# A change to a kernel

A Trainium2 kernel in raw Bass. Each change is traced through the code before it is run; then its result is given, and at the end why.

## The inputs

The reference program's inputs, by name, type and shape:

~~~text
L0_attn_x: float32 [8, 512, 128]
L0_attn_q_w: float32 [128, 128]
L0_attn_q_b: float32 [128]
L0_attn_k_w: float32 [128, 128]
L0_attn_k_b: float32 [128]
L0_attn_v_w: float32 [128, 128]
L0_attn_v_b: float32 [128]
L0_attn_conv_w: float32 [128, 1, 3]
L0_attn_conv_b: float32 [128]
L0_attn_out_w: float32 [128, 128]
L0_attn_out_b: float32 [128]
L0_ffn_Wg: float32 [128, 8]
L0_ffn_W1: float32 [8, 128, 512]
L0_ffn_b1: float32 [8, 512]
L0_ffn_W2: float32 [8, 512, 128]
L0_ffn_b2: float32 [8, 128]
L1_attn_qkv_w: float32 [384, 128]
L1_attn_qkv_b: float32 [384]
L1_attn_out_w: float32 [128, 128]
L1_attn_out_b: float32 [128]
L1_ffn_ln1_w: float32 [128]
L1_ffn_ln1_b: float32 [128]
L1_ffn_q_w: float32 [128, 128]
L1_ffn_q_b: float32 [128]
L1_ffn_k_w: float32 [128, 128]
L1_ffn_k_b: float32 [128]
L1_ffn_v_w: float32 [128, 128]
L1_ffn_v_b: float32 [128]
L1_ffn_o_w: float32 [128, 128]
L1_ffn_o_b: float32 [128]
L1_ffn_ln2_w: float32 [128]
L1_ffn_ln2_b: float32 [128]
L1_ffn_router_w: float32 [128, 16]
L1_ffn_fc1_w: float32 [16, 128, 512]
L1_ffn_fc1_b: float32 [16, 512]
L1_ffn_fc2_w: float32 [16, 512, 128]
L1_ffn_fc2_b: float32 [16, 128]
~~~

## The kernel

This version passes the check below. Parts that the changes do not touch are left out, as marked.

~~~python
from contextlib import ExitStack
import concourse.bass as bass
from concourse import mybir
P = 128
F32 = mybir.dt.float32
BF16 = mybir.dt.bfloat16
I32 = mybir.dt.int32
ALU = mybir.AluOpType
ACT = mybir.ActivationFunctionType
AX = mybir.AxisListType
B, S, C = 8, 512, 128
T = B * S
NT = T // P
TB = S // P
H, D = 16, 8
G = 4
HG = H // G
SCORE_SCALE = float(D) ** -0.5
EPS = 1e-5
MASKED = -1e30
FH = 512
FC = FH // P
Q_PARTS = (0, 0, 1, 0, 2, 1)
K_PARTS = (0, 1, 0, 2, 0, 1)
NPROD = len(Q_PARTS)
ROWS = NPROD * D
HALF = P // 2
MROW = ROWS
KMAX = ROWS
KSC = MROW + 3
WRITES = NPROD
SC_BANK = 0
MX_BANK = 3
RING = 3
O_BANK = 6
MISC = 7
GT_BANKS, GL_BANK = (0, 6), 1
XT_BANK, H_BANK, YT_BANK, Y_BANK = 0, 2, 6, 7
INV_BANK = YT_BANK
RING_E = 4
class Signal:
    def __init__(self, handle):
        self.h, self.base = handle, 0
    def at(self, n):
        return self.h, n + self.base
def broadcast_rows(ap, n):
    return ap.unsqueeze(1).to_broadcast([P, n, ap.shape[1]])
def broadcast_last(ap, n):
    return ap.unsqueeze(2).to_broadcast([P, ap.shape[1], n])
def statistics(nc, k, dve, src, twice):
    s, half = k.sig, C // 2
    def tiles(b):
        for t in range(TB):
            ins = nc.vector.bn_stats(k.st[:, bass.ds(b * (TB * 6) + t * 6, 6)], src[:, bass.ds(b * S + t * P, P)])
        ins.then_inc(s.ln_stats.h, 1)
    tiles(0)
    with dve.Fori(1, B, 1) as b:
        tiles(b)
    dve.wait_ge(*s.ln_stats.at(B))
    st = k.st[:, :].rearrange("p (t n) -> p t n", n=6)
    mean, dev, both = k.mean[:, :], k.dev[:, :], k.rstd[:, :]
    nc.vector.tensor_tensor(mean, st[:, :, 1], st[:, :, 4], ALU.add)
    nc.vector.tensor_tensor(dev, st[:, :, 1], st[:, :, 4], ALU.subtract)
    nc.vector.tensor_tensor(both, st[:, :, 2], st[:, :, 5], ALU.add).then_inc(s.ln_step.h, 1)
    dve.wait_ge(*s.ln_step.at(1))
    nc.vector.tensor_scalar(mean, mean, 0.5, None, ALU.mult)
    nc.vector.tensor_tensor(dev, dev, dev, ALU.mult).then_inc(s.ln_step.h, 1)
    dve.wait_ge(*s.ln_step.at(2))
    nc.vector.scalar_tensor_tensor(dev, dev, half / 2.0, both, ALU.mult, ALU.add).then_inc(s.ln_var.h, 1)
    dve.wait_ge(*s.ln_std.at(1))
    nc.vector.reciprocal(k.rstd[:, :], k.std[:, :]).then_inc(s.ln_rstd.h, 1)
    dve.wait_ge(*s.ln_rstd.at(1))
    if twice:
        nc.vector.tensor_tensor(dev, dev, k.rstd[:, :], ALU.mult).then_inc(s.ln_step.h, 1)
        dve.wait_ge(*s.ln_step.at(3))
        nc.vector.tensor_tensor(dev, dev, k.rstd[:, :], ALU.mult).then_inc(s.ln_var.h, 1)
        dve.wait_ge(*s.ln_std.at(2))
        nc.vector.reciprocal(k.rstd2[:, :], k.std[:, :]).then_inc(s.ln_step.h, 1)
        dve.wait_ge(*s.ln_step.at(4))
        nc.vector.tensor_tensor(k.rstd2[:, :], k.rstd2[:, :], k.rstd[:, :], ALU.mult).then_inc(s.ln_rstd.h, 1)
        dve.wait_ge(*s.ln_rstd.at(2))
def deviations(nc, k, act, twice):
    s = k.sig
    for n in range(1 + twice):
        act.wait_ge(*s.ln_var.at(n + 1))
        nc.scalar.activation(k.std[:, :], k.dev[:, :], ACT.Sqrt, bias=k.eps[:, 0:1], scale=1.0 / C).then_inc(s.ln_std.h, 1)
def normalise(nc, k, src, b, scale, dst):
    for t in range(TB):
        ins = nc.vector.tensor_scalar(dst(t), src[:, bass.ds(b * S + t * P, P)], k.mean[:, bass.ds(b * TB + t, 1)],
                                      scale[:, bass.ds(b * TB + t, 1)], ALU.subtract, ALU.mult)
    return ins
def attention(nc, k, w, src, dst, causal, twice=False):
    s, PS = k.sig, k.PS
    conv = w.conv_w is not None
    nk = S // 2 if conv else S
    KB = nk // P
    U = 4 * B
    if causal:
        chunks = ([(0, (h,), 512) for h in (0, 1, 2, 3)] + [(1, (h,), 384) for h in (0, 1, 2, 3)]
                  + [(kb, heads, S - kb * P) for kb in (2, 3) for heads in ((0, 2), (1, 3))])
        maxes = ([(3, (h,), 512) for h in (1, 0, 3, 2)] + [(2, (h,), 384) for h in (1, 0, 3, 2)]
                 + [(qb, heads, (qb + 1) * P) for qb in (1, 0) for heads in ((1, 3), (0, 2))])
        when = {"value_p": 2, "max_T": 2, "o_out": 2, "nm": 2, "o_T": 5, "value0": 8, "x_T": 8, "k": 8, "ctx_T": 8,
                "q": 11, "v": 11, "out": 11, "value1": 11}
        early, late = ((0,), (1,)), (2, 3)
    else:
        chunks = [(kb, (h,), 512) for kb in range(KB) for h in (0, 1, 2, 3)]
        maxes = [(qb, heads, nk) for qb in range(TB) for heads in ((1, 3), (0, 2))]
        when = {"value_p": 2, "max_T": 2, "o_out": 2, "nm": 2, "o_T": 4, "x_T": 5, "k": 5, "ctx_T": 5, "value0": 6,
                "q": 7, "v": 7, "out": 7}
        early, late = ((0,),), (1,)
    NCH, NMX = len(chunks), len(maxes)
    at = [sum(len(c[1]) * c[2] for c in chunks[:i]) for i in range(NCH)]
    last_of = [max(i for i in range(NCH) if chunks[i][0] == kb) for kb in range(KB)]
    def before(u, i, n):
        if i >= RING:
            return u * n + i - RING + 1
        return (u - 1) * n + max(j for j in range(n) if j % RING == i) + 1
    def order(u):
        b, g = u // G, u % G
        events = [("value_p", u - 1), ("o_out", u - 1), ("o_T", u - 1)] if u else []
        if u + 1 < U:
            events += [("max_T", u + 1), ("nm", u + 1)]
        if g == 0 and b + 1 < B:
            events += [("v", b + 1)]
        if g == 0 and b:
            events += [("ctx_T", b - 1)]
        if g == 1 and b:
            events += [("out", b - 1)]
        if g == 2 and b + 2 < B:
            events += [("x_T", b + 2), ("q", b + 2)]
        if g == 3 and b + 2 < B:
            events += [("k", b + 2)]
        events += [(f"value{i}", u) for i in range(len(early))]
        plan = []
        for i in range(NCH):
            plan.append(("score", i))
            if u + 2 < U:
                plan.append(("max", i))
            plan += [(name, n) for name, n in events if when[name] == i]
        return plan
    ENTRY = ("x_T", "q", "k")
    with nc.Block() as block:
        @block.tensor
        def _(pe):
            misc = [None]
            def take_misc():
                if misc[0] is not None:
                    pe.wait_ge(*misc[0][0].at(misc[0][1]))
            def mask(bank, col, half, table, widths):
                for j, (lo, hi) in enumerate(widths):
                    mm = pe.matmul(PS[:, bank, col + lo:col + hi], k.identh[half * HALF:(half + 1) * HALF, j, :],
                                   table[half * HALF:(half + 1) * HALF, j, lo:hi], start=False, stop=(j == 1))
                return mm
            def max_tile(u, t):
                b, g = u // G, u % G
                qb, heads, n = maxes[t]
                half, bank = heads[0] % 2, MX_BANK + t % RING
                if t == 0:
                    pe.wait_ge(*s.qk_landed[g].at(64 * (b + 1)))
                if before(u, t, NMX) > 0:
                    pe.wait_ge(*s.max_taken.at(before(u, t, NMX)))
                rows = slice(half * HALF, half * HALF + KMAX)
                for i, h in enumerate(heads):
                    mm = pe.matmul(PS[:, bank, i * n:(i + 1) * n], k.qa[rows, b % 2, g, h // 2, qb * P:(qb + 1) * P],
                                   k.ka[rows, b % 2, g, h // 2, 0:n], start=True, stop=not causal)
                    if causal:
                        mm = mask(bank, (i + 1) * n - P, half, k.mask_q, ((0, P), (HALF, P)))
                mm.then_inc(s.max_full.h, 1)
            def max_transpose(u):
                pe.wait_ge(*s.max_taken.at((u + 1) * NMX))
                take_misc()
                pe.transpose(PS[0:16, MISC, 0:P], k.mx[:, u % 2, :], k.ident[:, :]).then_inc(s.mT_full.h, 1)
                misc[0] = (s.mT_free, u + 1)
            def project(name, b):
                if name == "x_T":
                    pe.wait_ge(*s.xa_ready.at(b + 1))
                    take_misc()
                    for t in range(TB):
                        mm = pe.transpose(PS[:, MISC, t * P:(t + 1) * P], k.xa[:, t, :], k.ident[:, :])
                    mm.then_inc(s.xT_full.h, 1)
                    misc[0] = (s.xT_free, b + 1)
                if name == "q":
                    pe.wait_ge(*s.xT_free.at(b + 1))
                    take_misc()
                    pe.matmul(PS[:, MISC, :], w.wq, k.xnT[:, 1:S + 1], start=True, stop=True).then_inc(s.q_full.h, 1)
                    misc[0] = (s.q_free, b + 1)
                kv = k.xdT if conv else k.xnT[:, 1:S + 1]
                if name == "k":
                    if conv:
                        pe.wait_ge(*s.xd_ready.at(b + 1))
                    take_misc()
                    pe.matmul(PS[:, MISC, 0:nk], w.wk, kv[:, 0:nk], start=True, stop=True).then_inc(s.k_full.h, 1)
                    misc[0] = (s.k_free, b + 1)
                if name == "v":
                    take_misc()
                    for t in range(KB):
                        mm = pe.matmul(PS[:, MISC, t * P:(t + 1) * P], kv[:, t * P:(t + 1) * P], w.wv,
                                       start=True, stop=True)
                    mm.then_inc(s.v_full.h, 1)
                    misc[0] = (s.v_free, b + 1)
            def values(u, kb):
                g = u % G
                if kb == 0:
                    pe.wait_ge(*s.vs_ready.at(u + 1))
                    if u >= 1:
                        pe.wait_ge(*s.o_free.at(u))
                pe.wait_ge(*s.pt_ready.at(u * NCH + last_of[kb] + 1))
                q0 = kb * P if causal else 0
                for c, (kk, heads, n) in enumerate(chunks):
                    if kk != kb:
                        continue
                    for i, h in enumerate(heads):
                        mm = pe.matmul(PS[32 * h:32 * h + 32, O_BANK, q0:S], k.vs[:, g, kb, h, :],
                                       k.pt[:, u % 2, at[c] + i * n:at[c] + (i + 1) * n],
                                       start=(kb == 0), stop=(kb == KB - 1))
                if kb == KB - 1:
                    mm.then_inc(s.pv_done.h, 1)
            def tail(name, n):
                if name == "o_T":
                    pe.wait_ge(*s.o_free.at(n + 1))
                    take_misc()
                    for q in range(TB):
                        mm = pe.transpose(PS[:, MISC, q * P:(q + 1) * P], k.osb[:, q * P:(q + 1) * P], k.ident[:, :])
                    mm.then_inc(s.oT_full.h, 1)
                    misc[0] = (s.oT_free, n + 1)
                if name == "ctx_T":
                    pe.wait_ge(*s.oT_free.at(4 * n + 4))
                    take_misc()
                    for q in range(TB):
                        mm = pe.transpose(PS[:, MISC, q * P:(q + 1) * P], k.ctx[:, q, :], k.ident[:, :])
                    mm.then_inc(s.cT_full.h, 1)
                    misc[0] = (s.cT_free, n + 1)
                if name == "out":
                    pe.wait_ge(*s.cT_free.at(n + 1))
                    take_misc()
                    for q in range(TB):
                        mm = pe.matmul(PS[:, MISC, q * P:(q + 1) * P], k.ctxT[:, q * P:(q + 1) * P], w.wo,
# ... lines 239 to 291 left out
        def _(act):
            def chunk(u, c):
                kb, heads, n = chunks[c]
                act.wait_ge(*s.sc_full.at(u * NCH + c + 1))
                if c == 0 and u >= 2:
                    act.wait_ge(*s.pv_done.at(u - 1))
                nc.scalar.activation(k.pt[:, u % 2, at[c]:at[c] + len(heads) * n],
                                     PS[:, SC_BANK + c % RING, 0:len(heads) * n], ACT.Exp,
                                     scale=SCORE_SCALE).then_inc(s.pt_ready.h, 1)
            def copy(name, n):
                if name == "x_T":
                    act.wait_ge(*s.xT_full.at(n + 1))
                    if n >= 1:
                        act.wait_ge(*s.v_full.at(n - 1) if n >= 2 else s.v_full.at(1))
                        act.wait_ge(*s.k_full.at(n))
                        if conv:
                            act.wait_ge(*s.xd_ready.at(n))
                    if w.ln_w is not None:
                        nc.scalar.activation(k.xnT[:, 1:S + 1], PS[:, MISC, :], ACT.Identity, scale=w.ln_w,
                                             bias=w.ln_b).then_inc(s.xT_free.h, 1)
# ... lines 312 to 353 left out
        def _(dve):
            def norm(b):
                if b >= 1:
                    dve.wait_ge(*s.xT_full.at(b))
                if twice:
                    normalise(nc, k, src, b, k.rstd, lambda t: dst[:, bass.ds(b * S + t * P, P)])
                normalise(nc, k, src, b, k.rstd2 if twice else k.rstd, lambda t: k.xa[:, t, :]).then_inc(s.xa_ready.h, 1)
            def convolve(b):
                dve.wait_ge(*s.xT_free.at(b + 1))
# ... lines 363 to 367 left out
                nc.vector.tensor_scalar(k.cv[:, 0, :], tap(1), w.conv_w[:, 1:2], w.conv_b,
                                        ALU.mult, ALU.add).then_inc(s.cv_step.h, 1)
                dve.wait_ge(*s.cv_step.at(2 * b + 1))
                nc.vector.scalar_tensor_tensor(k.cv[:, 1, :], tap(0), w.conv_w[:, 0:1], k.cv[:, 0, :],
                                               ALU.mult, ALU.add).then_inc(s.cv_step.h, 1)
                dve.wait_ge(*s.cv_step.at(2 * b + 2))
                nc.vector.scalar_tensor_tensor(k.xdT, tap(2), w.conv_w[:, 2:3], k.cv[:, 1, :],
                                               ALU.mult, ALU.add).then_inc(s.xd_ready.h, 1)
            def value_rows(b):
                dve.wait_ge(*s.v_full.at(b + 1))
                if b >= 1:
                    dve.wait_ge(*s.vs_ready.at(4 * b))
                nc.vector.tensor_copy(k.vst[:, 0:KB, :], PS[:, MISC, 0:KB * P].rearrange("p (t c) -> p t c", c=P))\
                    .then_inc(s.v_free.h, 1)
            def max_tile(u, t):
                qb, heads, n = maxes[t]
                dve.wait_ge(*s.max_full.at(u * NMX + t + 1))
                if t == 0 and u >= 2:
                    dve.wait_ge(*s.mT_full.at(u - 1))
                out = k.mx[:, u % 2, :].rearrange("p (f s q) -> p f s q", f=2, q=TB)[:, heads[0] % 2,
                                                                                  heads[0] // 2:heads[-1] // 2 + 1, qb]
                nc.vector.tensor_reduce(out, PS[:, MX_BANK + t % RING, 0:len(heads) * n]
                                        .rearrange("p (h n) -> p h n", n=n), AX.X, ALU.max).then_inc(s.max_taken.h, 1)
            def tail(name, n):
                if name == "o_T":
                    b, g = n // G, n % G
                    dve.wait_ge(*s.oT_full.at(n + 1))
                    o_T = PS[:, MISC, :].rearrange("p (q h c) -> p q h c", q=TB, h=HG)
                    nc.vector.reciprocal(k.rec[:, :, :], o_T[:, :, :, D]).then_inc(s.rec_done.h, 1)
                    dve.wait_ge(*s.rec_done.at(n + 1))
                    if g == 0 and b >= 1:
                        dve.wait_ge(*s.cT_full.at(b))
                    nc.vector.tensor_tensor(k.ctx[:, :, g * 32:g * 32 + 32].rearrange("p q (h d) -> p q h d", h=HG),
                                            o_T[:, :, :, 0:D], k.rec[:, :, :].unsqueeze(3).to_broadcast([P, TB, HG, D]),
                                            ALU.mult).then_inc(s.oT_free.h, 1)
                if name == "out":
                    dve.wait_ge(*s.out_full.at(n + 1))
# ... lines 405 to 444 left out
        def _(pool):
# ... lines 446 to 461 left out
            def spread(b, g):
                if g == 0:
                    pool.wait_ge(*s.v_free.at(b + 1))
                if b >= 1:
                    pool.wait_ge(*s.pv_done.at(4 * b - 3 + g))
                pool.tensor_copy(k.vs[:, g, 0:KB, :, 0:D], k.vst[:, 0:KB, g * 32:g * 32 + 32]
                                 .rearrange("p t (h d) -> p t h d", h=HG)).then_inc(s.vs_ready.h, 1)
# ... lines 469 to 482 left out
            def norm(b):
                pool.wait_ge(*s.xT_full.at(b))
                scale = k.rstd2 if twice else k.rstd
                for t in range(TB):
                    n = b * TB + t
                    if twice:
                        pool.tensor_scalar(dst[:, n * P:(n + 1) * P], src[:, n * P:(n + 1) * P], k.mean[:, n:n + 1],
                                           k.rstd[:, n:n + 1], ALU.subtract, ALU.mult)
                    ins = pool.tensor_scalar(k.xa[:, t, :], src[:, n * P:(n + 1) * P], k.mean[:, n:n + 1],
                                             scale[:, n:n + 1], ALU.subtract, ALU.mult)
                ins.then_inc(s.xa_ready.h, 1)
            def add_bias(b):
                pool.wait_ge(*s.xa_ready.at(b + 1))
                base = (dst if twice else src)[:, b * S:(b + 1) * S].rearrange("p (t c) -> p t c", c=C)
                pool.tensor_tensor(base, base, broadcast_rows(w.ob, TB), ALU.add).then_inc(s.ob_added.h, 1)
# ... lines 498 to 523 left out
        def _(sp):
            def write_parts(b, side):
                parts, n, scratch = ((Q_PARTS, S, k.q_dram), (K_PARTS, nk, k.k_dram))[side]
                ready, written = ((s.qp_ready, s.q_written), (s.kp_ready, s.k_written))[side]
                if b >= 2:
                    for g in range(G):
                        sp.wait_ge(*s.qk_landed[g].at(64 * (b - 1)))
                sp.wait_ge(*ready.at(b + 1))
                for r, part in enumerate(parts):
                    sp.dma_start(scratch[b % 2, r, :, :, 0:n].rearrange("d h t -> h d t"),
                                 k.parts[:, side, part, 0:n]).then_inc(written.h, 16)
            def load(b, g):
                if b >= 2:
                    sp.wait_ge(*s.sc_full.at((4 * (b - 2) + g + 1) * NCH))
                for arr, scratch, written, n in ((k.qa, k.q_dram, s.q_written, S), (k.ka, k.k_dram, s.k_written, nk)):
                    sp.wait_ge(*written.at(16 * WRITES * (b + 1)))
                    for half in range(2):
                        heads = scratch[b % 2, :, :, g * HG:(g + 1) * HG, 0:n].rearrange("r d (s f) t -> (r d) f s t", f=2)
                        sp.dma_start(arr[half * HALF:half * HALF + ROWS, b % 2, g, :, 0:n],
                                     heads[:, half, :, :]).then_inc(s.qk_landed[g].h, 16)
            def put_max(u):
                b, g = u // G, u % G
                sp.wait_ge(*s.nm_ready.at(u + 1))
                for j in range(3):
                    row = MROW + j
                    sp.dma_start(k.qa[row:row + HALF + 1:HALF, b % 2, g, :, :].rearrange("f s (q t) -> f (s q) t", t=P),
                                 k.nm[:, u % 2, j, :]).then_inc(s.m_landed[g].h, 16)
            for side in range(2):
                write_parts(0, side)
            load(0, 0)
            load(0, 1)
            put_max(0)
            load(0, 2)
            load(0, 3)
            write_parts(1, 0)
            for u in range(U):
                b, g = u // G, u % G
                if g == 0 and b + 1 < B:
                    write_parts(b + 1, 1)
                if u + 1 < U:
                    put_max(u + 1)
                if g < 2 and b + 1 < B:
                    load(b + 1, 2 * g)
                    load(b + 1, 2 * g + 1)
                if g == 3 and b + 2 < B:
                    write_parts(b + 2, 0)
    counts = {
        s.ln_stats: B, s.ln_step: 2 + 2 * twice, s.ln_var: 1 + twice, s.ln_std: 1 + twice,
        s.ln_rstd: 1 + twice, s.xa_ready: B, s.ob_added: B, s.xT_full: B, s.xT_free: B, s.q_full: B,
        s.q_free: B, s.k_full: B, s.k_free: B, s.v_full: B, s.v_free: B, s.cT_full: B, s.cT_free: B,
        s.out_full: B, s.res_done: B, s.max_full: U * NMX, s.max_taken: U * NMX,
# ... lines 575 to 584 left out
def moe(nc, k, w, src, dst, E, capacity, gate_scale, renorm, src_scale):
    s, PS = k.sig, k.PS
    ST = capacity // P
    NE = NT * E
    PAIRS = E // 2
    TILES = E * ST
    TP = 8
    GELU = ACT.Gelu_apprx_tanh if w.gelu_tanh else ACT.Gelu
    NG = NT // TB
    def over_e(ap):
        return ap.unsqueeze(2).to_broadcast([P, NT, E])
    AHEAD = RING_E - 1
    with nc.Block() as block:
        @block.tensor
        def _(pe):
            def rows_transposed(i):
                pe.wait_ge(*s.gx_ready.at(i + 1))
                if i >= 2:
                    pe.wait_ge(*s.gT_free.at(i - 1))
                for t in range(TB):
                    at = (i * TB + t) * P
                    mm = pe.transpose(PS[:, GT_BANKS[i % 2], t * P:(t + 1) * P], k.xn[:, at:at + P], k.ident[:, :])
                mm.then_inc(s.gT_full.h, 1)
            def route(i):
                pe.wait_ge(*s.gT_free.at(i + 1))
                if i >= 1:
                    pe.wait_ge(*s.gl_free.at(i))
                for t in range(TB):
                    mm = pe.matmul(PS[:, GL_BANK, t * E:(t + 1) * E], k.xnT[:, 1 + t * P:1 + (t + 1) * P], w.wg,
                                   start=True, stop=True)
                mm.then_inc(s.gl_full.h, 1)
# ... lines 616 to 625 left out
            def occupants(c, i, first=False, last=False):
                for n in range(TP):
                    t = i * TP + n
                    mm = pe.matmul(PS[:, INV_BANK, 0:2 * TILES], k.at_rank[:, c, bass.ds(t * P, P)],
                                   k.in_tile[:, c, bass.ds(t * (2 * TILES), 2 * TILES)],
                                   start=first and n == 0, stop=last and n == TP - 1)
                return mm
# ... lines 633 to 640 left out
            def rows_T(e):
                par, ring = e % 2, e % RING_E
                pe.wait_ge(*s.xe_landed[ring].at(16 * ST * (e // RING_E + 1)))
                if e >= 2:
                    pe.wait_ge(*s.eT_free.at(e - 1))
                for t in range(ST):
                    mm = pe.transpose(PS[:, XT_BANK + par, t * P:(t + 1) * P], k.xe[ring][:, t, :], k.ident[:, :])
                mm.then_inc(s.eT_full.h, 1)
            def hidden(e):
                par = e % 2
                pe.wait_ge(*s.eT_free.at(e + 1))
                pe.wait_ge(*s.w1_landed[par].at(16 * (e // 2 + 1)))
                for f in range(FC):
                    if e >= 1:
                        pe.wait_ge(*s.act_done.at(e * FC - FC + f + 1))
                    pe.matmul(PS[:, H_BANK + f, 0:capacity], k.w1[:, par, f * P:(f + 1) * P],
                              k.xeT[:, par, 0:capacity], start=True, stop=True).then_inc(s.h_full.h, 1)
# ... lines 658 to 667 left out
            def rows_back(e):
                pe.wait_ge(*s.yT_free.at(e + 1))
                if e >= 1:
                    pe.wait_ge(*s.y_ready.at(e))
                for t in range(ST):
                    mm = pe.transpose(PS[:, Y_BANK, t * P:(t + 1) * P], k.yT[:, e % 2, t * P:(t + 1) * P], k.ident[:, :])
                mm.then_inc(s.y_full.h, 1)
# ... lines 675 to 684 left out
        def _(act):
            def route(i):
                act.wait_ge(*s.gT_full.at(i + 1))
                nc.scalar.activation(k.xnT[:, 1:S + 1], PS[:, GT_BANKS[i % 2], :], ACT.Copy).then_inc(s.gT_free.h, 1)
                act.wait_ge(*s.gl_full.at(i + 1))
                nc.scalar.activation(k.logits[:, i * (TB * E):(i + 1) * (TB * E)], PS[:, GL_BANK, 0:TB * E],
                                     ACT.Copy).then_inc(s.gl_free.h, 1)
            deviations(nc, k, act, False)
            for i in range(NG):
                route(i)
            act.wait_ge(*s.diff_ready.at(1))
            nc.scalar.activation(k.ra[:, 0:NE], k.ra[:, 0:NE], ACT.Exp).then_inc(s.exp_ready.h, 1)
            act.wait_ge(*s.diff_ready.at(2))
            nc.scalar.activation(k.rv[:, 6, :], k.rv[:, 6, :], ACT.Exp).then_inc(s.exp_ready.h, 1)
            for e in range(E):
                for f in range(FC):
                    act.wait_ge(*s.h_full.at(e * FC + f + 1))
                    if f == 0 and e >= 2:
                        act.wait_ge(*s.yT_full.at(e - 1))
                    nc.scalar.activation(k.hT[:, e % 2, f, 0:capacity], PS[:, H_BANK + f, 0:capacity], GELU,
                                         bias=w.b1[:, e * FC + f:e * FC + f + 1]).then_inc(s.act_done.h, 1)
        @block.vector
        def _(dve):
            affine = w.ln_w is not None
            def norm(i):
                rows = lambda t: k.xn[:, bass.ds(i * S + t * P, P)]
                ins = normalise(nc, k, src, i, k.rstd, rows)
                if affine:
                    four = k.xn[:, bass.ds(i * S, S)].rearrange("p (t c) -> p t c", c=C)
                    ins.then_inc(s.ga_step.h, 1)
                    dve.wait_ge(*s.ga_step.at(2 * i + 1))
                    nc.vector.tensor_tensor(four, four, broadcast_rows(w.ln_w, TB), ALU.mult).then_inc(s.ga_step.h, 1)
                    dve.wait_ge(*s.ga_step.at(2 * i + 2))
                    ins = nc.vector.tensor_tensor(four, four, broadcast_rows(w.ln_b, TB), ALU.add)
                ins.then_inc(s.gx_ready.h, 1)
# ... lines 720 to 725 left out
            def link(ins):
                ins.then_inc(s.rt_step.h, 1)
                steps[0] += 1
                dve.wait_ge(*s.rt_step.at(steps[0]))
# ... lines 730 to 734 left out
            TOP, LAST = (0, 1), (2, 3)
            def choose(c, values):
                link(red(v(TOP[c]), values, AX.X, ALU.max))
                link(tt(rb, values, over_e(v(TOP[c])), ALU.is_equal))
                link(tt(rb, rb, broadcast_rows(w.down, NT), ALU.mult))
                link(red(v(LAST[c]), rb, AX.X, ALU.max))
                tt(onehot[c], rb, over_e(v(LAST[c])), ALU.is_equal).then_inc(s.choice_ready.h, 1)
                dve.wait_ge(*s.choice_ready.at(c + 1))
            dve.wait_ge(*s.gl_free.at(NG))
            choose(0, logits)
            tt(ra, logits, over_e(v(TOP[0])), ALU.subtract).then_inc(s.diff_ready.h, 1)
            link(nc.vector.scalar_tensor_tensor(rc, onehot[0], MASKED, logits, ALU.mult, ALU.add))
            choose(1, rc)
            tt(v(6), v(TOP[1]), v(TOP[0]), ALU.subtract).then_inc(s.diff_ready.h, 1)
            dve.wait_ge(*s.exp_ready.at(1))
            link(red(v(4), ra, AX.X, ALU.add))
            link(nc.vector.reciprocal(v(4), v(4)))
            dve.wait_ge(*s.exp_ready.at(2))
            link(tt(v(5), v(6), v(4), ALU.mult))
            dve.wait_ge(*s.xn_stored.at(16 * NG))
            for c in range(2):
# ... lines 756 to 759 left out
                for e in range(E):
                    ins = nc.vector.tensor_tensor_scan(upto[:, :, e], k.ones_t[:, :], total[:, :, e], 0.0, ALU.mult, ALU.add)
                link(ins)
                link(tt(rb, upto, total, ALU.subtract))
                link(tt(rb, rb, within, ALU.add))
                if c == 1:
                    link(nc.vector.tensor_scalar(k.before[:, 0:E], rc[:, NT - 1, :], float(w.counted), None, ALU.min))
                    link(tt(rb, rb, broadcast_rows(k.before[:, 0:E], NT), ALU.add))
                link(tt(rb, rb, onehot[c], ALU.mult))
                link(red(v(7), rb, AX.X, ALU.add))
                link(nc.vector.tensor_scalar(v(8 + c), v(7), float(capacity), None, ALU.is_lt))
                link(nc.vector.tensor_scalar(v(6), v(7), float(P), None, ALU.is_ge))
                for n in range(2, ST):
                    link(nc.vector.scalar_tensor_tensor(v(6), v(7), float(n * P), v(6), ALU.is_ge, ALU.add))
                link(nc.vector.scalar_tensor_tensor(v(7), v(6), -float(P), v(7), ALU.mult, ALU.add))
                link(nc.vector.scalar_tensor_tensor(v(6), v(LAST[c]), -float(ST), v(6), ALU.mult, ALU.add))
                link(nc.vector.tensor_scalar(v(6), v(6), float(TILES), None, ALU.add))
                tt(k.at_rank[:, c, :].rearrange("p (t r) -> p t r", r=P), broadcast_rows(k.count[:, :], NT),
                   v(7).unsqueeze(2).to_broadcast([P, NT, P]), ALU.is_equal)
                marks = k.in_tile[:, c, 0:NT * 2 * TILES].rearrange("p (t a n) -> p t a n", a=2, n=TILES)
                low, high = marks[:, :, 0, :], marks[:, :, 1, :]
                link(tt(high, broadcast_rows(k.count[:, 0:TILES], NT), v(6).unsqueeze(2).to_broadcast([P, NT, TILES]),
                        ALU.is_equal))
                link(nc.vector.tensor_scalar(low, high, k.lane[:, 0:1], None, ALU.mult))
                tt(high, high, k.row_high[:, c, :].unsqueeze(2).to_broadcast([P, NT, TILES]), ALU.mult)\
                    .then_inc(s.marks_ready.h, 1)
            dve.wait_ge(*s.inv_full.at(1))
            goes, comes = k.ra[:, 0:TILES], k.rb[:, 0:TILES]
            link(nc.vector.tensor_scalar(goes, PS[:, INV_BANK, 0:TILES], float(2 * T), None, ALU.add))
            link(tt(goes, goes, PS[:, INV_BANK, TILES:2 * TILES], ALU.add))
            nc.vector.tensor_copy(k.idx[:, 1, 0:TILES], goes)
            link(nc.vector.tensor_scalar(comes, goes, float(T), None, ALU.is_ge))
            link(nc.vector.scalar_tensor_tensor(comes, comes, -float(T), goes, ALU.mult, ALU.add))
            link(nc.vector.tensor_scalar(comes, comes, float(T - 1), None, ALU.min))
            nc.vector.tensor_copy(k.idx[:, 0, 0:TILES], comes).then_inc(s.idx_ready.h, 1)
            if renorm[0] == "add":
                link(tt(v(6), v(4), v(5), ALU.add))
                link(nc.vector.tensor_scalar(v(6), v(6), renorm[1], None, ALU.add))
            for c in range(2):
                link(tt(v(4 + c), v(4 + c), v(8 + c), ALU.mult))
            if renorm[0] == "max":
                link(tt(v(6), v(4), v(5), ALU.add))
                link(nc.vector.tensor_scalar(v(6), v(6), renorm[1], None, ALU.max))
            link(nc.vector.reciprocal(v(6), v(6)))
            for c in range(2):
                link(nc.vector.scalar_tensor_tensor(v(4 + c), v(4 + c), gate_scale, v(6), ALU.mult, ALU.mult))
            if src_scale:
                for i in range(NG):
                    ins = nc.vector.scalar_tensor_tensor(dst[:, i * S:(i + 1) * S], src[:, i * S:(i + 1) * S], src_scale,
                                                         dst[:, i * S:(i + 1) * S], ALU.mult, ALU.add)
                link(ins)
            k.route_steps = steps[0]
            def rows(e):
                dve.wait_ge(*s.eT_full.at(e + 1))
                if e >= 2:
                    dve.wait_ge(*s.h_full.at((e - 1) * FC))
                nc.vector.tensor_copy(k.xeT[:, e % 2, 0:capacity], PS[:, XT_BANK + e % 2, 0:capacity]).then_inc(s.eT_free.h, 1)
            def out_T(e):
                dve.wait_ge(*s.yT_full.at(e + 1))
                if e >= 2:
                    dve.wait_ge(*s.y_full.at(e - 1))
                nc.vector.tensor_copy(k.yT[:, e % 2, 0:capacity], PS[:, YT_BANK, 0:capacity]).then_inc(s.yT_free.h, 1)
            def result(e):
                ring = e % RING_E
                dve.wait_ge(*s.y_full.at(e + 1))
                if e >= RING_E:
                    dve.wait_ge(*s.y_stored[ring].at(16 * ST * (e // RING_E)))
                b2 = w.b2[:, e * C:(e + 1) * C].unsqueeze(1).to_broadcast([P, ST, C])
                nc.vector.tensor_tensor(k.ys[ring][:, 0:ST, :], PS[:, Y_BANK, 0:capacity]
                                        .rearrange("p (t c) -> p t c", c=C), b2, ALU.add).then_inc(s.y_ready.h, 1)
# ... lines 830 to 837 left out
            for i in range(NG):
                dve.wait_ge(*s.gathered[i].at(16 * 2))
                for c in range(2):
                    for t in range(i * TB, (i + 1) * TB):
                        ins = nc.vector.scalar_tensor_tensor(dst[:, t * P:(t + 1) * P], k.rows_back[:, c, t, :],
                                                             k.rv[:, 4 + c, t:t + 1], dst[:, t * P:(t + 1) * P],
                                                             ALU.mult, ALU.add)
                    ins.then_inc(s.combined.h, 1)
                    dve.wait_ge(*s.combined.at(2 * i + c + 1))
        @block.gpsimd
        def _(pool):
            def fetch(e):
                for t in range(ST):
                    n = e * ST + t
                    pool.indirect_dma_start(k.xe[e % RING_E][:, t, :], None, k.xn_dram[:, :],
                                            bass.IndirectOffsetOnAxis(k.idx[:, 0, n:n + 1], 0),
                                            bounds_check=T - 1, oob_is_err=False).then_inc(s.xe_landed[e % RING_E].h, 16)
            def deliver(e):
                pool.wait_ge(*s.y_ready.at(e + 1))
                for t in range(ST):
                    n = e * ST + t
                    pool.indirect_dma_start(k.y_rows[:, :], bass.IndirectOffsetOnAxis(k.idx[:, 1, n:n + 1], 0),
                                            k.ys[e % RING_E][:, t, :], None, bounds_check=2 * T - 1,
                                            oob_is_err=False).then_inc(s.y_stored[e % RING_E].h, 16)
            pool.wait_ge(*s.xn_stored.at(16 * NG))
            pool.wait_ge(*s.idx_ready.at(1))
            for e in range(AHEAD):
                fetch(e)
            for e in range(E):
                if e + AHEAD < E:
                    if e >= 1:
                        pool.wait_ge(*s.eT_full.at(e))
                    fetch(e + AHEAD)
                deliver(e)
        @block.sync
        def _(sp):
            def load_weights(j, par):
                e = 2 * j + par
                if not (isinstance(j, int) and j < 1):
                    sp.wait_ge(*s.yT_full.at(e - 1))
                sp.dma_start(k.w1[:, par, :], w.w1[bass.ds(e * C, C), :]).then_inc(s.w1_landed[par].h, 16)
                sp.dma_start(k.w2[:, par, :, :], w.w2[bass.ds(e * FH, FH), :].rearrange("(f p) c -> p f c", p=P))\
                    .then_inc(s.w2_landed[par].h, 16)
            def store_rows(i):
                sp.wait_ge(*s.gx_ready.at(i + 1))
                sp.dma_start(k.xn_dram[i * S:(i + 1) * S, :].rearrange("(t p) c -> p t c", p=P),
                             k.xn[:, i * S:(i + 1) * S].rearrange("p (t c) -> p t c", c=C)).then_inc(s.xn_stored.h, 16)
            def load_results(i):
                for c in range(2):
                    sp.dma_start(k.rows_back[:, c, i * TB:(i + 1) * TB, :], k.y_rows[c * T + i * S:c * T + (i + 1) * S, :]
                                 .rearrange("(t p) c -> p t c", p=P)).then_inc(s.gathered[i].h, 16)
            for i in range(NG):
                store_rows(i)
            for e in range(E):
                load_weights(e // 2, e % 2)
            for ring in range(RING_E):
                sp.wait_ge(*s.y_stored[ring].at(16 * ST * (E // RING_E)))
            for i in range(NG):
                load_results(i)
    counts = {
        s.ln_stats: B, s.ln_step: 2, s.ln_var: 1, s.ln_std: 1, s.ln_rstd: 1, s.gx_ready: NG, s.gT_full: NG, s.gT_free: NG, s.gl_full: NG,
        s.gl_free: NG, s.choice_ready: 2, s.diff_ready: 2, s.exp_ready: 2, s.rank_full: 2,
        s.rt_step: k.route_steps, s.idx_ready: 1, s.marks_ready: 2, s.inv_full: 1, s.xn_stored: 16 * NG, s.eT_full: E, s.eT_free: E,
        s.h_full: FC * E, s.act_done: FC * E, s.yT_full: E, s.yT_free: E, s.y_full: E, s.y_ready: E, s.combined: 2 * NG,
    }
    if w.ln_w is not None:
        counts[s.ga_step] = 2 * NG
    for group in (s.w1_landed, s.w2_landed):
# ... lines 906 to 911 left out
class Signals:
    def __init__(self, new):
# ... lines 914 to 916 left out
        self.ln_std = new("ln_std")
        self.ln_rstd = new("ln_rstd")
        self.xa_ready = new("xa_ready")
        self.ob_added = new("ob_added")
# ... lines 921 to 940 left out
        self.vs_ready = new("vs_ready")
        self.qk_landed = [new(f"qk_landed{g}") for g in range(G)]
        self.m_landed = [new(f"m_landed{g}") for g in range(G)]
        self.max_full, self.max_taken = new("max_full"), new("max_taken")
        self.sc_full, self.pt_ready = new("sc_full"), new("pt_ready")
        self.gx_ready = new("gx_ready")
        self.ga_step = new("ga_step")
        self.gT_full, self.gT_free = new("gT_full"), new("gT_free")
        self.gl_full, self.gl_free = new("gl_full"), new("gl_free")
        self.choice_ready = new("choice_ready")
        self.diff_ready, self.exp_ready = new("diff_ready"), new("exp_ready")
        self.rank_full = new("rank_full")
        self.rt_step = new("rt_step")
        self.marks_ready = new("marks_ready")
        self.inv_full = new("inv_full")
        self.idx_ready = new("idx_ready")
        self.xn_stored = new("xn_stored")
        self.xe_landed = [new(f"xe_landed{i}") for i in range(RING_E)]
        self.w1_landed = [new(f"w1_landed{i}") for i in range(2)]
        self.w2_landed = [new(f"w2_landed{i}") for i in range(2)]
        self.eT_full, self.eT_free = new("eT_full"), new("eT_free")
        self.h_full, self.act_done = new("h_full"), new("act_done")
        self.yT_full, self.yT_free = new("yT_full"), new("yT_free")
        self.y_full, self.y_ready = new("y_full"), new("y_ready")
        self.y_stored = [new(f"y_stored{i}") for i in range(RING_E)]
        self.gathered = [new(f"gathered{i}") for i in range(NT // TB)]
        self.combined = new("combined")
class Buffers:
    pass
STAGES = ("moe0", "attn0", "moe0", "attn1f", "moe1", "attn1", "attn1f", "moe1")
def program(nc, a, out):
    ctx = ExitStack()
    with ctx:
        def sb(name, shape, dt=F32):
            return ctx.enter_context(nc.sbuf_tensor(name, [P] + shape, dt))
        k = Buffers()
        k.sig = Signals(lambda name: Signal(ctx.enter_context(nc.semaphore(name))))
        s_in = ctx.enter_context(nc.semaphore("inputs_landed"))
        k.zeroed = ctx.enter_context(nc.semaphore("y_rows_zeroed"))
        s_xn = ctx.enter_context(nc.semaphore("xn_zeroed"))
        s_vs = ctx.enter_context(nc.semaphore("vs_zeroed"))
        s_down = ctx.enter_context(nc.semaphore("down_made"))
        s_fill = ctx.enter_context(nc.semaphore("const_filled"))
        s_mask = ctx.enter_context(nc.semaphore("masks_made"))
        s_out = ctx.enter_context(nc.semaphore("stored"))
        x, hid = sb("x", [T * C // P]), sb("hid", [T * C // P])
        k.xn = sb("xn", [T * C // P])
        k.PS = ctx.enter_context(nc.psum_tensor("PS", [P, 8, 512], F32))
        k.ident, k.identh = sb("ident", [P]), sb("identh", [2, P], BF16)
        k.mask_q, k.mask_k = sb("mask_q", [2, P], BF16), sb("mask_k", [2, P], BF16)
        k.tri, k.onesb, k.ones_t = sb("tri", [P], BF16), sb("onesb", [P], BF16), sb("ones_t", [NT])
        down_i = sb("down_i", [16], I32)
        down8, down16 = sb("down8", [8]), sb("down16", [16])
        k.xa, k.st, k.eps = sb("xa", [TB, C]), sb("st", [NT * 6]), sb("eps", [1])
        k.mean, k.dev, k.std, k.rstd, k.rstd2 = (sb(n, [NT]) for n in ("mean", "dev", "std", "rstd", "rstd2"))
        k.xnT = sb("xnT", [S + 2])
        k.xdT = sb("xdT", [S // 2])[:, :]
        k.cv = sb("cv", [2, S // 2])
        k.q32, k.k32 = sb("q32", [S])[:, :], sb("k32", [S])
        k.rest, k.restk = sb("rest", [S]), sb("restk", [S])
        k.parts = sb("parts", [2, 3, S], BF16)
        k.vst = sb("vst", [TB, C])
        k.vs = sb("vs", [G, TB, HG, 32])
        k.qa, k.ka = sb("qa", [2, G, 2, S], BF16), sb("ka", [2, G, 2, S], BF16)
        k.mx = sb("mx", [2, 16])
        k.nm32 = sb("nm32", [2, 2, P])[0:16]
        k.nm = sb("nm", [2, 3, P], BF16)[0:16]
        k.osb = sb("osb", [S])[:, :]
        k.rec = sb("rec", [TB, HG])
        k.ctx = sb("ctx", [TB, C])
        k.ctxT = sb("ctxT", [S])[:, :]
        k.pt = sb("pt", [2, 5120])
        k.at_rank = k.pt[:, :, :].bitcast(BF16)[:, :, 0:NT * P]
        k.rows_back = k.pt[:, :, 0:NT * C].rearrange("p c (t d) -> p c t d", d=C)
        k.logits, k.ra, k.rb, k.rc, k.rd = (sb(f"r{i}", [NT * 16]) for i in range(5))
        k.onehot = sb("onehot", [2, NT * 16], BF16)
        k.rv, k.before, k.idx = sb("rv", [10, NT]), sb("before", [16]), sb("idx", [2, 64], I32)
        k.count, k.lane, k.row_high = sb("count", [P]), sb("lane", [1]), sb("row_high", [2, NT], BF16)
        count_i, lane_i, high_i = sb("count_i", [P], I32), sb("lane_i", [1], I32), sb("high_i", [2 * NT], I32)
        k.in_tile = k.xn[:, :].bitcast(BF16).rearrange("p (c n) -> p c n", c=2)
        part = lambda i, n=1: k.pt[:, :, i * S:(i + n) * S]
        k.hT = part(0, FC).rearrange("p e (f n) -> p e f n", f=FC)
        k.w2 = part(4).rearrange("p e (f c) -> p e f c", f=FC)
        rows = lambda i: [part(i)[:, e, :].rearrange("p (t c) -> p t c", c=C) for e in range(2)]
        k.xe, k.ys = rows(5) + rows(9), rows(6) + [k.vst, k.ctx]
        k.yT = k.qa[:, :, 0:2, :, :].rearrange("p b g s t -> p b (g s t)").bitcast(F32)
        k.xeT, k.w1 = part(7), part(8)
        k.q_dram = nc.dram_tensor("q_parts", (2, NPROD, D, H, S), BF16).ap()
        k.k_dram = nc.dram_tensor("k_parts", (2, NPROD, D, H, S), BF16).ap()
        ROWS_Y = 2 * T
        k.xn_dram = nc.dram_tensor("xn_rows", (T, C), F32).ap()
        k.y_rows = nc.dram_tensor("y_rows", (ROWS_Y, C), F32).ap()
        loads = [(x[:, :].rearrange("p (t c) -> p t c", c=C), a["x"].rearrange("b (t p) c -> p (b t) c", p=P))]
        def weight(name, src, n=C):
            tile = sb(name, [n])
            loads.append((tile[:, :], src))
            return tile[:, :]
        def rows_of(v):
            return v.partition_broadcast(P)
        def column(v):
            return v.rearrange("(p o) -> p o", o=1)
        def attention_weights(tag, q, kk, v, o, qb, kb, vb, ob, ln_w=None, ln_b=None, conv_w=None, conv_b=None):
            m = Buffers()
            m.wq, m.wk = weight(tag + "wq", q), weight(tag + "wk", kk)
            m.wv, m.wo = weight(tag + "wv", v), weight(tag + "wo", o)
            m.qb, m.kb = weight(tag + "qb", column(qb), 1), weight(tag + "kb", column(kb), 1)
            m.vb, m.ob = weight(tag + "vb", column(vb), 1), weight(tag + "ob", rows_of(ob))
            m.ln_w = m.ln_b = m.conv_w = m.conv_b = None
            if ln_w is not None:
                m.ln_w, m.ln_b = weight(tag + "lw", column(ln_w), 1), weight(tag + "lb", column(ln_b), 1)
            if conv_w is not None:
                m.conv_w, m.conv_b = weight(tag + "cw", conv_w, 3), weight(tag + "cb", column(conv_b), 1)
            return m
        attn0 = attention_weights("a0", a["a0_qw"], a["a0_kw"], a["a0_vw"], a["a0_ow"], a["a0_qb"], a["a0_kb"],
                                  a["a0_vb"], a["a0_ob"], conv_w=a["a0_cw"], conv_b=a["a0_cb"])
        w3, b3 = a["a1_w"], a["a1_b"]
        attn1 = attention_weights("a1", w3[:, 0:C], w3[:, C:2 * C], w3[:, 2 * C:3 * C], a["a1_ow"], b3[0:C],
                                  b3[C:2 * C], b3[2 * C:3 * C], a["a1_ob"])
        attn1f = attention_weights("af", a["f1_qw"], a["f1_kw"], a["f1_vw"], a["f1_ow"], a["f1_qb"], a["f1_kb"],
                                   a["f1_vb"], a["f1_ob"], ln_w=a["f1_l1w"], ln_b=a["f1_l1b"])
        def expert_weights(tag, g, w1, b1, w2, b2, E, down):
            m = Buffers()
            m.wg = weight(tag + "g", g, E)
            m.w1, m.w2 = w1.rearrange("e c f -> (e c) f"), w2.rearrange("e f c -> (e f) c")
            m.b1 = weight(tag + "b1", b1, E * FC)
            m.b2 = weight(tag + "b2", rows_of(b2.rearrange("e c -> (e c)")), E * C)
            m.ln_w = m.ln_b = None
            m.down = down
            return m
        ffn0 = expert_weights("f0", a["f0_g"], a["f0_w1"], a["f0_b1"], a["f0_w2"], a["f0_b2"], 8, down8[:, :])
        ffn0.gelu_tanh, ffn0.counted = True, 256
        ffn1 = expert_weights("f1", a["f1_g"], a["f1_w1"], a["f1_b1"], a["f1_w2"], a["f1_b2"], 16, down16[:, :])
        ffn1.gelu_tanh, ffn1.counted = False, T
        ffn1.ln_w, ffn1.ln_b = weight("l2w", rows_of(a["f1_l2w"])), weight("l2b", rows_of(a["f1_l2b"]))
        with nc.Block() as block:
            @block.sync
            def _(sp):
                for tile, source in loads:
                    sp.dma_start(tile, source).then_inc(s_in, 16)
                sp.wait_ge(s_xn, 1)
                for half in range(2):
                    n = ROWS_Y // 2
                    sp.dma_start(k.y_rows[half * n:(half + 1) * n, :].rearrange("(p r) c -> p (r c)", p=P),
                                 k.xn[:, :]).then_inc(k.zeroed, 16)
                sp.wait_ge(s_in, 16 * len(loads))
            @block.vector
            def _(dve):
                nc.vector.memset(k.xn[:, :], 0.0).then_inc(s_xn, 1)
                nc.vector.memset(k.ka[32:64, :, :, :, :], 1.0)
                nc.vector.memset(k.ka[96:128, :, :, :, :], 1.0)
                nc.vector.memset(k.onesb[:, :], 1.0)
                nc.vector.memset(k.ones_t[:, :], 1.0)
                nc.vector.memset(k.eps[:, :], EPS)
                nc.vector.memset(k.xnT[:, 0:1], 0.0)
                dve.wait_ge(s_vs, 1)
                nc.vector.memset(k.vs[:, :, :, :, D:D + 1], 1.0)
                dve.wait_ge(s_down, 2)
                nc.vector.tensor_copy(k.count[:, :], count_i[:, :])
                nc.vector.tensor_copy(k.lane[:, :], lane_i[:, :])
                nc.vector.tensor_copy(k.row_high[:, :, :].rearrange("p c t -> p (c t)"), high_i[:, :])
                nc.vector.tensor_copy(down16[:, :], down_i[:, :])
                nc.vector.tensor_scalar(down8[:, :], down_i[:, 0:8], -8.0, None, ALU.add)
            @block.gpsimd
            def _(pool):
                pool.iota(down_i[:, :], pattern=[[-1, 16]], base=16, channel_multiplier=0).then_inc(s_down, 1)
                pool.iota(count_i[:, :], pattern=[[1, P]], base=0, channel_multiplier=0)
                pool.iota(lane_i[:, :], pattern=[[0, 1]], base=0, channel_multiplier=1)
                pool.iota(high_i[:, :], pattern=[[P, 2 * NT]], base=-2 * T, channel_multiplier=0).then_inc(s_down, 1)
                pool.memset(k.vs[:, :, :, :, :], 0.0).then_inc(s_vs, 1)
                pool.memset(k.ident[:, :], 0.0)
                pool.memset(k.identh[:, :, :], 0.0)
                pool.memset(k.mask_q[:, :, :], 0.0)
                pool.memset(k.mask_k[:, :, :], 0.0)
                pool.memset(k.tri[:, :], 1.0).then_inc(s_fill, 1)
                pool.wait_ge(s_fill, 1)
                pool.affine_select(out=k.ident[:, :], in_=k.ident[:, :], compare_op=ALU.not_equal, fill=1.0, base=0,
                                   pattern=[[-1, P]], channel_multiplier=1)
                for half in range(2):
                    if half:
                        pool.wait_ge(s_mask, 1)
                    for j in range(2):
                        at = lambda m: m[half * HALF:(half + 1) * HALF, j, :]
                        row = HALF * j
                        pool.affine_select(out=at(k.identh), in_=at(k.identh), compare_op=ALU.not_equal, fill=1.0,
                                           base=row, pattern=[[-1, P]], channel_multiplier=1)
                        pool.affine_select(out=at(k.mask_q), in_=at(k.mask_q), compare_op=ALU.is_ge, fill=MASKED,
                                           base=row, pattern=[[-1, P]], channel_multiplier=1)
                        ins = pool.affine_select(out=at(k.mask_k), in_=at(k.mask_k), compare_op=ALU.is_ge, fill=MASKED,
                                                 base=-row, pattern=[[1, P]], channel_multiplier=-1)
                    ins.then_inc(s_mask, 1)
                pool.wait_ge(s_mask, 2)
                pool.affine_select(out=k.tri[:, :], in_=k.tri[:, :], compare_op=ALU.is_gt, fill=0.0, base=0,
                                   pattern=[[1, P]], channel_multiplier=-1)
        for stage in STAGES:
            if stage == "moe0":
                moe(nc, k, ffn0, x, x, 8, 256, 0.5, ("add", 1e-9), 0.0)
            elif stage == "attn0":
                attention(nc, k, attn0, x, x, False)
            elif stage == "attn1f":
                attention(nc, k, attn1f, x, hid, True, twice=True)
            elif stage == "moe1":
                moe(nc, k, ffn1, hid, x, 16, 2 * T // 16, 0.5 * 0.8, ("max", 1.1920929e-07), 0.5)
            elif stage == "attn1":
                attention(nc, k, attn1, x, x, True)
        with nc.Block() as block:
            @block.sync
            def _(sp):
                sp.dma_start(out.rearrange("b (t p) c -> p (b t) c", p=P),
                             x[:, :].rearrange("p (t c) -> p t c", c=C)).then_inc(s_out, 16)
                sp.wait_ge(s_out, 16)
def layout(np, i):
    t = lambda n: np.ascontiguousarray(i[n].T)
    b1 = lambda n: np.ascontiguousarray(i[n].reshape(-1, FC, P).transpose(2, 0, 1).reshape(P, -1))
    return {
        "x": i["L0_attn_x"],
        "a0_qw": t("L0_attn_q_w"), "a0_kw": t("L0_attn_k_w"), "a0_vw": t("L0_attn_v_w"), "a0_ow": t("L0_attn_out_w"),
        "a0_qb": i["L0_attn_q_b"], "a0_kb": i["L0_attn_k_b"], "a0_vb": i["L0_attn_v_b"], "a0_ob": i["L0_attn_out_b"],
        "a0_cw": i["L0_attn_conv_w"].reshape(C, 3), "a0_cb": i["L0_attn_conv_b"],
        "f0_g": i["L0_ffn_Wg"], "f0_w1": i["L0_ffn_W1"], "f0_b1": b1("L0_ffn_b1"), "f0_w2": i["L0_ffn_W2"],
        "f0_b2": i["L0_ffn_b2"],
        "a1_w": t("L1_attn_qkv_w"), "a1_b": i["L1_attn_qkv_b"], "a1_ow": t("L1_attn_out_w"), "a1_ob": i["L1_attn_out_b"],
        "f1_l1w": i["L1_ffn_ln1_w"], "f1_l1b": i["L1_ffn_ln1_b"],
        "f1_qw": i["L1_ffn_q_w"], "f1_kw": i["L1_ffn_k_w"], "f1_vw": i["L1_ffn_v_w"], "f1_ow": i["L1_ffn_o_w"],
        "f1_qb": i["L1_ffn_q_b"], "f1_kb": i["L1_ffn_k_b"], "f1_vb": i["L1_ffn_v_b"], "f1_ob": i["L1_ffn_o_b"],
        "f1_l2w": i["L1_ffn_ln2_w"], "f1_l2b": i["L1_ffn_ln2_b"], "f1_g": i["L1_ffn_router_w"],
        "f1_w1": i["L1_ffn_fc1_w"], "f1_b1": b1("L1_ffn_fc1_b"), "f1_w2": i["L1_ffn_fc2_w"], "f1_b2": i["L1_ffn_fc2_b"],
    }
def kernel(**inputs):
    import numpy as np
    import concourse.bacc as bacc
    from concourse.bass_utils import run_bass_kernel_spmd
    nc = bacc.Bacc("TRN2", target_bir_lowering=False, num_devices=1)
    arrays, args = {}, {}
    for name, array in layout(np, {n: np.asarray(v) for n, v in inputs.items()}).items():
        array = np.ascontiguousarray(array)
        arrays[f"in_{name}"] = array
        args[name] = nc.dram_tensor(f"in_{name}", array.shape, mybir.dt.from_np(array.dtype), kind="ExternalInput").ap()
    out = nc.dram_tensor("out", (B, S, C), F32, kind="ExternalOutput").ap()
    program(nc, args, out)
    r = run_bass_kernel_spmd(nc, [arrays], core_ids=[0])
    return r.results[0]["out"]
~~~

## The check

Each version is built for the chip and then run in the instruction-level simulator with its race detector on. The run must end, and the outputs must be finite and agree with the reference within bounds. A version can fail by a data race, a semaphore race, a deadlock, NaN or inf, wrong values, a read of memory that it has not written, or a refusal by the build. The simulator fills memory that was never written with NaN and refuses most reads of bytes that still belong to an earlier tile. The race detector takes semaphore waits and drains, with what follows from them, as order. Queue order serves between TensorE's matmuls and transposes, except in the row-tile case below; on another engine it does not order a compute instruction's write after an earlier compute instruction's read, whatever the distance. It also counts as data races, when nothing orders them, two engines on one PSUM bank and 32-partition quadrant, reads included; two matmuls from different row tiles of one tiling mode into one bank and quadrant; and two Pool instructions in which different Q7 cores both read or both write the same 16 partitions, the cores being counted from each operand's start partition. A wait on an engine's compute instruction covers its earlier compute instructions. Most reads of SBUF or PSUM bytes last written under another tensor's name are refused, padding included.

## Change 1, to the kernel above

~~~diff
--- before.py
+++ after.py
@@ -68,8 +68,11 @@
     dve.wait_ge(*s.ln_step.at(2))
     nc.vector.scalar_tensor_tensor(dev, dev, half / 2.0, both, ALU.mult, ALU.add).then_inc(s.ln_var.h, 1)
     dve.wait_ge(*s.ln_std.at(1))
-    nc.vector.reciprocal(k.rstd[:, :], k.std[:, :]).then_inc(s.ln_rstd.h, 1)
+    nc.vector.tensor_scalar(k.rstd[:, :], k.dev[:, :], 1.0 / C, EPS, ALU.mult, ALU.add).then_inc(s.ln_rstd.h, 1)
     dve.wait_ge(*s.ln_rstd.at(1))
+    nc.vector.tensor_scalar(k.rstd2[:, :].bitcast(I32), k.rstd[:, :].bitcast(I32), 1, None, ALU.logical_shift_right).then_inc(s.ln_rstd.h, 1)
+    dve.wait_ge(*s.ln_rstd.at(2))
+    nc.vector.tensor_scalar(k.rstd2[:, :].bitcast(I32), k.rstd2[:, :].bitcast(I32), -1.0, float(0x5f3759df), ALU.mult, ALU.add)
     if twice:
         nc.vector.tensor_tensor(dev, dev, k.rstd[:, :], ALU.mult).then_inc(s.ln_step.h, 1)
         dve.wait_ge(*s.ln_step.at(3))
~~~

### Trace

1. The diff has one hunk, in `statistics`, DVE only.
   - The `reciprocal` of `k.std` into `k.rstd` is replaced by `k.rstd = k.dev / C + EPS`, still incrementing `ln_rstd`.
   - A shift right by 1 is added, from the int32 view of `k.rstd` into `k.rstd2`, with a second `ln_rstd` increment.
   - A wait `ln_rstd.at(2)` is added.
   - An in-place multiply-add on `k.rstd2` follows, with no increment.
   - `counts` is not touched.

2. Legality of the operands. All are [P, NT] SBUF fp32 tiles (NT = 32). `bitcast(I32)` keeps 4 bytes per element. Every address is 4-byte aligned and each op has one tensor input. The Trainium skill says logical shifts are exact on the 32-bit lane, while arithmetic goes through fp32 and is exact only below 2^24. The magic constant 0x5f3759df therefore rounds, which costs accuracy but is no refusal. `dev` and `rstd` are written before they are read, so no unwritten bytes are met.

3. What value does `k.rstd` hold now? `dev` holds the summed squares (`both + dev*half/2`), so `dev/C + EPS` is variance plus eps. Nothing afterwards turns `k.rstd` into an inverse root; the estimate goes to `k.rstd2`. With twice False, `normalise(..., k.rstd, ...)` in both `moe` and `attention` multiplies by var + eps instead of 1/std. For a variance of 4 the factor is 4 where 0.5 is right. The results are finite and wrong unless the variance is near 1. In the twice path, `dev * k.rstd * k.rstd` is also formed from the variance, and `k.rstd2` is overwritten by `reciprocal(k.std)`. The estimate is never used.

4. First stage, `moe0`, twice False, base 0. The `rstd` write brings `ln_rstd` to 1, and wait 1 orders the shift's read. The shift brings it to 2, and wait 2 orders the multiply-add. `normalise` reads `k.rstd` after wait 1. There is no race here. ACT needs only `ln_var`, and its `ln_std` increment is still consumed by `ln_std.at(1)`. Nothing blocks.

5. End of `moe0`. The semaphore stands at 2, but `counts` says `s.ln_rstd: 1`. The loop that uses `counts` is left out. `Signal` has `base`, and `at(n)` returns `n + self.base`, so the printed lines indicate that base advances by the count, to 1, while the hardware value is 2.

6. Second stage, `attn0`, base 1. `ln_rstd.at(1)` is value 2, which the semaphore already holds before the new `rstd` write finishes. Is the shift's read of `k.rstd` ordered by anything else? Between the write and the shift stands only that wait. The Trainium skill warns that the DRAIN between Vector instructions does not make a same-engine read-after-write safe without a semaphore, and the detector does not take DVE queue order as order. The read of `k.rstd` is unordered with its write.

7. The next wait in the same stage, `at(2)`, is value 3. The `rstd` write's increment alone supplies 3, since the shift would supply 4. The multiply-add's read and write of `k.rstd2` is then unordered with the shift's write. `normalise` reads `k.rstd` after value 3, so that read is covered by the write.

8. Does the finding depend on the unseen base update? Take an exact base for the stage `attn1f`, twice True. `rstd` gives 1, the shift gives 2, and the final `rstd2 * rstd` with `.then_inc(s.ln_rstd.h, 1)` gives 3. The closing wait is `ln_rstd.at(2)`, already met by the shift. `normalise(..., k.rstd2, ...)` then reads `k.rstd2` with no wait on its last writer. In `norm(0)` the xT_full wait is skipped, since b is 0. This is a data race inside one stage, independent of the left-out lines.

9. Can the ordering be a semaphore race instead? All `ln_rstd` increments come from DVE in queue order and every wait is DVE's own. No second engine increments it, so the stale wait shows up as unordered memory accesses. A deadlock is excluded because every threshold is met on time or too early, never too late. NaN is unlikely: var + eps is positive, and sqrt and reciprocal see positive values.

10. Weighing. Wrong normalisation is certain, but it is compared only once the run has ended. The unordered DVE accesses to `k.rstd` and `k.rstd2` are met during the run, as early as the second stage and again in `attn1f`, on every schedule. The forecast is a data race, with wrong values as the fault behind it.

Verdict before the run: it fails with a data race (chance of passing: 2 in 100).

### Result

The version failed with a data race.

~~~text
RaceCondition: Single-core race (core 0)
READ(rstd) without proper synchronization with prior op WRITE(rstd) which is DVE instruction #287, but this READ is only synchronized with DVE instructions through #286.
Prior Instruction I-4552 : DVE TensorScalarPtr wait:S[ln_std]>=2 out=[dt.float32@rstd_set:[[32, 128], [1, 32]]] in=[dt.float32@dev_set:[[32, 128], [1, 32]], 0.0078125, 0.00001] op0=AluOpType.mult reverse0=False op1=AluOpType.add reverse1=False apply_transpose=False is_tensor_scalar_addr=False is_scalar_tensor_tensor=False is_tensor_tensor_scan=False negate_second_output=False  update:S[ln_rstd]++1
Current Instruction I-4554 : DVE TensorScalarPtr wait:S[ln_rstd]>=2 out=[dt.int32@rstd2_set:[[32, 128], [1, 32]]] in=[dt.int32@rstd_set:[[32, 128], [1, 32]], 1] op0=AluOpType.logical_shift_right reverse0=False op1=AluOpType.bypass reverse1=False apply_transpose=False is_tensor_scalar_addr=False is_scalar_tensor_tensor=False is_tensor_tensor_scan=False negate_second_output=False  update:S[ln_rstd]++1
~~~

## Trying a fix

Step 6: in `attn0`, I-4554's `ln_rstd>=2` was already met by `moe0`, so its READ(rstd) reaches only DVE #286, not I-4552's write, #287. Counts must cover every increment; steps 7 and 8 need fresh waits too, and step 3 needs the estimate refined into `rstd`.

~~~diff
--- before.py
+++ after.py
@@ -69,16 +69,26 @@
     nc.vector.scalar_tensor_tensor(dev, dev, half / 2.0, both, ALU.mult, ALU.add).then_inc(s.ln_var.h, 1)
     dve.wait_ge(*s.ln_std.at(1))
-    nc.vector.tensor_scalar(k.rstd[:, :], k.dev[:, :], 1.0 / C, EPS, ALU.mult, ALU.add).then_inc(s.ln_rstd.h, 1)
+    nc.vector.tensor_scalar(k.rstd[:, :], k.dev[:, :], 1.0 / C, EPS, ALU.mult, ALU.add).then_inc(s.ln_step.h, 1)
+    dve.wait_ge(*s.ln_step.at(3))
+    nc.vector.tensor_scalar(k.rstd2[:, :].bitcast(I32), k.rstd[:, :].bitcast(I32), 1, None, ALU.logical_shift_right).then_inc(s.ln_step.h, 1)
+    dve.wait_ge(*s.ln_step.at(4))
+    nc.vector.tensor_scalar(k.rstd2[:, :].bitcast(I32), k.rstd2[:, :].bitcast(I32), -1.0, float(0x5f3759df), ALU.mult, ALU.add).then_inc(s.ln_step.h, 1)
+    var, root, work = k.rstd[:, :], k.rstd2[:, :], k.std[:, :]
+    for n in range(3):
+        dve.wait_ge(*s.ln_step.at(5 + 3 * n))
+        nc.vector.scalar_tensor_tensor(work, root, -0.5, root, ALU.mult, ALU.mult).then_inc(s.ln_step.h, 1)
+        dve.wait_ge(*s.ln_step.at(6 + 3 * n))
+        nc.vector.tensor_tensor(work, work, var, ALU.mult).then_inc(s.ln_step.h, 1)
+        dve.wait_ge(*s.ln_step.at(7 + 3 * n))
+        nc.vector.scalar_tensor_tensor(root if n < 2 else var, work, 1.5, root, ALU.add, ALU.mult)\
+            .then_inc(s.ln_step.h if n < 2 else s.ln_rstd.h, 1)
     dve.wait_ge(*s.ln_rstd.at(1))
-    nc.vector.tensor_scalar(k.rstd2[:, :].bitcast(I32), k.rstd[:, :].bitcast(I32), 1, None, ALU.logical_shift_right).then_inc(s.ln_rstd.h, 1)
-    dve.wait_ge(*s.ln_rstd.at(2))
-    nc.vector.tensor_scalar(k.rstd2[:, :].bitcast(I32), k.rstd2[:, :].bitcast(I32), -1.0, float(0x5f3759df), ALU.mult, ALU.add)
     if twice:
         nc.vector.tensor_tensor(dev, dev, k.rstd[:, :], ALU.mult).then_inc(s.ln_step.h, 1)
-        dve.wait_ge(*s.ln_step.at(3))
+        dve.wait_ge(*s.ln_step.at(14))
         nc.vector.tensor_tensor(dev, dev, k.rstd[:, :], ALU.mult).then_inc(s.ln_var.h, 1)
         dve.wait_ge(*s.ln_std.at(2))
         nc.vector.reciprocal(k.rstd2[:, :], k.std[:, :]).then_inc(s.ln_step.h, 1)
-        dve.wait_ge(*s.ln_step.at(4))
+        dve.wait_ge(*s.ln_step.at(15))
         nc.vector.tensor_tensor(k.rstd2[:, :], k.rstd2[:, :], k.rstd[:, :], ALU.mult).then_inc(s.ln_rstd.h, 1)
         dve.wait_ge(*s.ln_rstd.at(2))
@@ -572,5 +582,5 @@
                     write_parts(b + 2, 0)
     counts = {
-        s.ln_stats: B, s.ln_step: 2 + 2 * twice, s.ln_var: 1 + twice, s.ln_std: 1 + twice,
+        s.ln_stats: B, s.ln_step: 13 + 2 * twice, s.ln_var: 1 + twice, s.ln_std: 1 + twice,
         s.ln_rstd: 1 + twice, s.xa_ready: B, s.ob_added: B, s.xT_full: B, s.xT_free: B, s.q_full: B,
         s.q_free: B, s.k_full: B, s.k_free: B, s.v_full: B, s.v_free: B, s.cT_full: B, s.cT_free: B,
@@ -899,5 +909,5 @@
                 load_results(i)
     counts = {
-        s.ln_stats: B, s.ln_step: 2, s.ln_var: 1, s.ln_std: 1, s.ln_rstd: 1, s.gx_ready: NG, s.gT_full: NG, s.gT_free: NG, s.gl_full: NG,
+        s.ln_stats: B, s.ln_step: 13, s.ln_var: 1, s.ln_std: 1, s.ln_rstd: 1, s.gx_ready: NG, s.gT_full: NG, s.gT_free: NG, s.gl_full: NG,
         s.gl_free: NG, s.choice_ready: 2, s.diff_ready: 2, s.exp_ready: 2, s.rank_full: 2,
         s.rt_step: k.route_steps, s.idx_ready: 1, s.marks_ready: 2, s.inv_full: 1, s.xn_stored: 16 * NG, s.eT_full: E, s.eT_free: E,
~~~

Eleven added `ln_step` increments make 13, or 15 with `twice`, and both counts match. `ln_rstd` keeps its printed counts and again marks the finished inverse root. ACT is done with `std` before DVE borrows it, and rewrites it only after `ln_var` reaches 2. Three Newton rounds should bring the estimate near fp32 accuracy despite the rounded constant. The remaining risks are integer conversion in the simulator, a left-out user of `ln_step`, and small differences that flip an expert choice. Chance of passing: 83 in 100.

The patched version passed the check.

The pass confirms that 13 and 15 `ln_step` increments with matching counts leave no stale wait, and that three Newton rounds give values within bounds; it was not run on a chip. It cures the fault. ACT's `Sqrt` remains, and the `twice` path keeps its second square root and reciprocal, so the estimate serves only the first root. Raising the `ln_rstd` entries in both `counts` would also mend the reported pair, but with `twice` the closing wait would have to become `ln_rstd.at(3)` too; this was not run. No hunk was tested alone.

## Why change 1 failed

The check takes semaphore waits and drains as order, and Vector queue order does not serve for this read. The Trainium skill says of a chip that the DRAIN does not make a same-engine read-after-write safe, and measured stale reads, so a stale read there is possible (this kernel not run on one). Before the change, one `ln_rstd` increment per untwiced stage, and two with `twice`, matched `counts`, so each stage's first wait met its own write. The shift's added increment made two in an untwiced stage against a count of one, and the increment left over met the next stage's first wait.

The trace in hindsight. The forecast was right, and steps 5 and 6 decided it. Step 5 rested on the left-out code that uses `counts`; the printed thresholds `ln_std>=2` and `ln_rstd>=2` bear out the base of 1. The counts in step 7 (3 from the write, 4 from the shift) recompute correctly, but its pair and the `attn1f` race of step 8 were not reached, since the check stopped earlier. The wrong values of step 3 were likewise never compared; the patched version refines the estimate into `rstd` along with the waits, so its pass does not test them apart. Step 8 also assumed, unseen, that the DVE runs `norm(0)`. Neither step 7 nor step 8 was needed for the finding.

To carry over. When an edit adds a `then_inc` on a semaphore reused over stages by a base, compare the increments per stage with its entry in `counts`, then test the next stage's first wait against the value left over. Recount as well every later wait on that semaphore within the same stage.
